# A change to a kernel

A Trainium2 kernel in raw Bass. Each change is traced through the code before it is run; then its result is given, and at the end why.

## The inputs

From the reference program:

~~~python
kernel_name = 'mk_decoder_postln_d2_seqx_r8_2d2056'
~~~

The reference program's inputs, by name, type and shape:

~~~text
x: float32 [2, 512, 128]
ctx_768: float32 [2, 77, 96]
mask_BxS_bf1: bool [2, 512]
mask_BxS2_bf1: bool [2, 77]
L0_attn_w_attn: float32 [128, 384]
L0_attn_w_proj: float32 [128, 128]
L0_xattn_Wq: float32 [128, 128]
L0_xattn_Wk: float32 [96, 128]
L0_xattn_Wv: float32 [96, 128]
L0_xattn_W_film_in: float32 [128, 256]
L0_xattn_b_film_in: float32 [256]
L0_xattn_W_film_out: float32 [128, 256]
L0_xattn_b_film_out: float32 [256]
L0_xattn_g_norm_in: float32 [128]
L0_xattn_b_norm_in: float32 [128]
L0_xattn_g_norm_out: float32 [128]
L0_xattn_b_norm_out: float32 [128]
L0_xattn_g_ffn: float32 [128]
L0_xattn_b_ffn: float32 [128]
L0_xattn_W1: float32 [128, 512]
L0_xattn_b1: float32 [512]
L0_xattn_W2: float32 [512, 128]
L0_xattn_b2: float32 [128]
L0_xattn_log_dt: float32 [128]
L0_xattn_A_re: float32 [128, 64]
L0_xattn_A_im: float32 [128, 64]
L0_xattn_C_re: float32 [128, 64]
L0_xattn_C_im: float32 [128, 64]
L0_xattn_D_skip: float32 [128]
L0_xattn_mod_gate: float32 []
L0_ffn_sim_matrix: float32 [128, 16]
L0_ffn_gates: float32 [16]
L0_ffn_q_proj: float32 [16, 128, 64]
L0_ffn_k_proj: float32 [16, 128, 64]
L0_ffn_v_proj: float32 [16, 128, 64]
L0_ffn_o_proj: float32 [16, 64, 128]
L1_attn_Wq: float32 [64, 128]
L1_attn_Wk: float32 [64, 128]
L1_attn_Wv: float32 [64, 128]
L1_attn_Qc: float32 [8, 64, 64]
L1_attn_Vc: float32 [8, 64, 128]
L1_attn_Wa_w: float32 [512, 128]
L1_attn_Wa_b: float32 [512]
L1_attn_Wo: float32 [128, 1024]
L1_attn_gamma: float32 [128]
L1_attn_beta: float32 [128]
L1_xattn_Wq: float32 [128, 128]
L1_xattn_bq: float32 [128]
L1_xattn_Wk: float32 [96, 128]
L1_xattn_bk: float32 [128]
L1_xattn_Wv: float32 [96, 128]
L1_xattn_bv: float32 [128]
L1_xattn_Wo: float32 [128, 128]
L1_xattn_bo: float32 [128]
L1_ffn_Wg: float32 [128, 16]
L1_ffn_W1: float32 [16, 128, 256]
L1_ffn_b1: float32 [16, 256]
L1_ffn_W11: float32 [16, 128, 256]
L1_ffn_b11: float32 [16, 256]
L1_ffn_W2: float32 [16, 256, 128]
L1_ffn_b2: float32 [16, 128]
L1_ffn_Ws1: float32 [128, 512]
L1_ffn_bs1: float32 [512]
L1_ffn_Ws11: float32 [128, 512]
L1_ffn_bs11: float32 [512]
L1_ffn_Ws2: float32 [512, 128]
L1_ffn_bs2: float32 [128]
~~~

## The kernel

This version passes the check below. Parts that the changes do not touch are left out, as marked.

~~~python
from contextlib import ExitStack
import numpy as np
import concourse.bass as bass
from concourse import mybir
F32 = mybir.dt.float32
BF16 = mybir.dt.bfloat16
U8 = mybir.dt.uint8
U32 = mybir.dt.uint32
ALU = mybir.AluOpType
ACT = mybir.ActivationFunctionType
AX = mybir.AxisListType
P = 128
B, T, C = 2, 512, 128
NT = B * T // P
HT = NT // B
BANKS = 8
F32R = mybir.dt.float32r
VERY_LOW = -3.0e38
def spread(ap, axis, shape):
    return ap.unsqueeze(axis).broadcast_to(shape)
def low_part(eng, low, x, high):
    return eng.tensor_tensor(low, x, high.bitcast(F32), ALU.subtract)
def three_passes(pe, out, weights, data, start, stop, **kw):
    for n, (w, d) in enumerate(((0, 0), (0, 1), (1, 0))):
        ins = pe.matmul(out, weights[w], data[d], start=(start and n == 0),
                        stop=(stop and n == 2), **kw)
# ... lines 27 to 29 left out
class Steps:
    def __init__(self, eng, sem, start):
        self.eng, self.sem, self.n = eng, sem, start
    def mark(self, ins):
        ins.then_inc(self.sem, 1)
        self.n += 1
    def wait(self):
        self.eng.wait_ge(self.sem, self.n)
    def __call__(self, ins):
        self.mark(ins)
        self.wait()
class Slot:
    def __init__(self, ps, filled, drained, use):
        self.ps, self.filled, self.drained, self.use = ps, filled, drained, use
    def claim(self, pe):
        if self.use > 1:
            pe.wait_ge(self.drained, self.use - 1)
    def ready(self, eng):
        eng.wait_ge(self.filled, self.use)
    def taken(self, eng):
        eng.wait_ge(self.drained, self.use)
class Ring:
    def __init__(self, core):
        self.core, self.uses = core, [0] * BANKS
    def plan(self, names, banks):
        out, at = {}, 0
        for name in names:
            k = banks[at % len(banks)]
            at += 1
            self.uses[k] += 1
            out[name] = Slot(self.core.bank[k], self.core.filled[k], self.core.drained[k], self.uses[k])
        return out
# ... lines 62 to 68 stand in the diff
        self.dve_step = self.sem("vector_step")
        self.act_step = self.sem("scalar_step")
        self.pool_step = self.sem("pool_step")
        self.count = {"dve": 0, "act": 0, "pool": 0}
        self.loaded = {}
        self.tiles = {}
        self.to_load = []
    def sem(self, name):
        return self.ctx.enter_context(self.nc.semaphore(name))
# ... lines 78 to 82 left out
    def tile(self, name, shape, dt=F32, ctx=None):
        return (ctx or self.ctx).enter_context(self.nc.sbuf_tensor(name, shape, dt))
    def resident(self, name, shape, dt=F32, ctx=None):
        self.tiles[name] = self.tile(name, shape, dt, ctx)
        return self.tiles[name]
# ... lines 88 to 95 left out
class Norm:
    def __init__(self, core):
        self.core = core
# ... lines 99 to 107 left out
    def dve(self, dve, step, src, dst, eps=1e-5):
# ... lines 109 to 113 left out
        step.wait()
        for i in range(HT):
            step.mark(dve.bn_aggr(self.mean_var[:, k, i], self.stats[:, k, i]))
        step.wait()
# ... lines 118 to 121 left out
        step(dve.scalar_tensor_tensor(root, square, 1.5, root, ALU.add, ALU.mult))
        for i in range(HT):
            step.mark(dve.tensor_scalar(dst[:, i], src[:, i], self.mean_var[:, k, i, 0:1], root[:, i:i + 1],
                                        ALU.subtract, ALU.mult))
    def act(self, act, step):
        k = self.on_act % 2
        self.on_act += 1
        act.wait_ge(self.variance_ready, self.on_act)
# ... lines 130 to 135 stand in the diff
    plan += [("x", x[:, HT * b:HT * b + HT], io["x"][b].rearrange("(i p) c -> p i c", p=P)) for b in range(B)]
    plan += [("lin", n, None, F32, None) for n in ("w_attn", "head_of", "causal", "head_block", "lin_w_proj")]
    plan += [("ssk", "modes", None, F32, None),
             ("ssk", "log_dt", [P, P], F32, io["log_dt"].partition_broadcast(P))]
    plan += [("ssk", n, None, F32, None) for n in ("ssk_phase", "lag_a", "lag_b")]
    plan += [("xa", "rows", [P, io["rows"].shape[0]], F32, io["rows"].partition_broadcast(P)),
             ("xa", "cols", None, F32, None)]
    plan += [("xa", n, None, F32, None)
             for n in ("xa_wq", "xa_wk", "xa_wv", "ctxT", "head4_of", "xa_wfilm", "film_bias", "xa_w1")]
    plan += [("xa", "xa_w2", [P, 4, P], F32, io["xa_w2"].rearrange("(j p) c -> p j c", p=P)),
             ("xa", "mask_ctx", [P, B, G], U8, io["mask_ctx"].partition_broadcast(P)),
             ("xa", "mask_text", None, U8, None)]
    plan += [("ea", "sim", None, F32, None), ("ea", "expert_row", None, BF16, io["expert_row"].bitcast(BF16)),
# ... lines 149 to 154 stand in the diff
            if group != "x" and own is place:
                shape, dt, _ = rest
                core.resident(name, shape or list(io[name].shape), dt, place)
    for name in ("taps", "kernel_re", "kernel_im"):
        core.resident(name, [P, LT, P], F32, core.early)
    core.resident("far", [P, P, LA], F32, core.early)
    core.resident("near", [P, P, LB], F32, core.early)
    send(core, [p if p[0] == "x" else (p[0], whole(core.tiles[p[1]]), io[p[1]] if p[4] is None else p[4])
                for p in plan])
def load_waves(core):
    plan = []
    for group, names in (("kernel_dft", ("cos_lag", "sin_lag")), ("dft", ("cos_half", "sin_half"))):
        for name in names:
            core.resident(name, [P, LT, T], F32, core.early)
            plan.append((group, core.tiles[name][:, :, :], core.io[name].rearrange("(l p) f -> p l f", p=P)))
    send(core, plan)
def whole(tile):
    return tile[tuple(slice(None) for _ in tile.shape)]
def late(core, plan, group, name, shape=None, dt=F32, src=None):
    src = core.io[name] if src is None else src
    core.resident(name, list(shape or src.shape), dt, core.late)
    plan.append((group, whole(core.tiles[name]), src))
def load_gated(core):
    io, plan = core.io, []
    for name in ("ga_vcT", "ga_wqv", "ga_wkk", "ga_wa", "restart"):
        late(core, plan, "ga", name)
# ... lines 181 to 191 stand in the diff
        if n == 0:
            for name, shape, dt in (("em_up", [P, NU, 2 * HE], F32), ("em_up_high", [P, NU, 2 * HE], F32R),
                                    ("em_up_low", [P, NU, 2 * HE], F32R), ("em_down", [P, NU, 2, P], F32)):
                core.resident(name, shape, dt, core.late)
        for name in ("em_up", "em_down"):
            plan.append((f"em_{n}", core.tiles[name][:, units], io[name][:, units]))
    send(core, plan)
def send(core, plan):
    counts = {}
    for group, _, _ in plan:
        counts[group] = counts.get(group, 0) + 16
    for group, n in counts.items():
        core.loaded[group] = (core.sem(f"{group}_loaded"), n)
    core.to_load += plan
def linear_attention(core, x, out):
    nc = core.nc
    H, D = 16, C // 16
    E = D + 1
    with ExitStack() as ctx:
        def sb(name, shape, dt=F32):
            return core.tile("lin_" + name, shape, dt, ctx)
        def sem(name):
            return ctx.enter_context(nc.semaphore("lin_" + name))
        w_attn, w_proj = core.tiles["w_attn"], core.tiles["lin_w_proj"]
        ident, causal = core.tiles["ident"], core.tiles["causal"]
        head_of, head_block = core.tiles["head_of"], core.tiles["head_block"]
        xT = sb("xT", [P, NT, P])
        qT = sb("qT", [P, NT, P])
        kT = sb("kT", [P, NT, P])
        k_rows = sb("k_rows", [P, NT, P])
        v_one = sb("v_one", [P, NT, H, E])
# ... lines 223 to 227 left out
        den = sb("den", [P, 2, H])
        y = sb("y", [P, 2, P])
        yT = sb("yT", [P, 2, P])
        res = sb("res", [P, NT, P])
        features = []
        for b in range(B):
            lo, hi = HT * b, HT * b + HT
            features += [(f"q{b}", qT[:, lo:hi], P), (f"k{b}", kT[:, lo:hi], P),
                         (f"ks{b}0", k_rows[:, lo:lo + 2], None), (f"ks{b}1", k_rows[:, lo + 2:hi], None)]
        plan = []
# ... lines 238 to 245 left out
        ring = core.ring.plan(plan, range(BANKS - 1))
        running = core.bank[BANKS - 1][:, 0:H * E]
        ones_ready = sem("ones_ready")
# ... lines 249 to 252 left out
        wide_ready = sem("wide_ready")
# ... lines 254 to 256 left out
        with nc.Block() as block:
# ... lines 258 to 261 left out
            def _(pe):
# ... lines 263 to 282 left out
                def weigh(g):
                    pe.wait_ge(elu_done, 4 * (g // HT) + 4)
                    pe.wait_ge(wide_ready, g + 1)
# ... lines 286 to 290 left out
                def gather(g):
# ... lines 292 to 294 left out
                    if g % HT:
                        pe.wait_ge(state_ready, g - g // HT)
                        pe.matmul(s.ps[:, 0:H * E], qT[:, g], state[:, g % 2], start=True, stop=False,
                                  skip_group_check=True)
# ... lines 299 to 304 left out
                    if g % HT < HT - 1:
                        if g == HT:
                            pe.wait_ge(state_ready, HT - 1)
                        pe.matmul(running, k_rows[:, g], v_one[:, g], start=(g % HT == 0), stop=True,
                                  skip_group_check=True).then_inc(summed, 1)
                def project(g):
# ... lines 311 to 313 left out
                    pe.transpose(s.ps[:, 0:P], y[:, g % 2], ident[:, :]).then_inc(s.filled, 1)
                    o.claim(pe)
                    s.taken(pe)
                    pe.matmul(o.ps[:, 0:P], yT[:, g % 2], w_proj[:, :], start=True, stop=True).then_inc(o.filled, 1)
# ... lines 318 to 326 left out
            def _(act):
                step = core.steps(act, "act")
                load_exp_and_log(act)
                for b in range(B):
                    s = ring[f"xT{b}"]
                    s.ready(act)
                    act.copy(xT[:, HT * b:HT * b + HT], s.ps[:, :]).then_inc(s.drained, 1)
                    for n in range(4 * b, 4 * b + 4):
# ... lines 335 to 343 left out
                        act.activation(exp_of[:, n % 2, 0:w], src, ACT.Exp).then_inc(elu_exp, 1)
# ... lines 345 to 347 left out
                        else:
                            ins.then_inc(k_rows_relu, 1)
                            act.wait_ge(ones_ready, 1)
# ... lines 351 to 356 left out
                for g in range(NT):
# ... lines 358 to 363 left out
                    act.copy(yT[:, g % 2], s.ps[:, 0:P]).then_inc(s.drained, 1)
# ... lines 365 to 368 left out
            def _(pool):
                pool.memset(v_one[:, :, :, D:E], 1.0).then_inc(ones_ready, 1)
                core.wait_loaded(pool, "lin")
                for g in range(NT):
# ... lines 373 to 377 left out
                    pool.tensor_tensor(q_wide[:, g % 2], spread(qT[:, g], 1, [P, H, P]),
                                       spread(head_of[:, :], 2, [P, H, P]), ALU.mult).then_inc(wide_ready, 1)
            @block.vector
            def _(dve):
                step = core.steps(dve, "dve")
                core.wait_loaded(dve, "x", "lin")
                rows = 0
                for n, (name, dst, _) in enumerate(features):
# ... lines 386 to 389 left out
                    else:
                        rows += 1
                        dve.wait_ge(k_rows_relu, rows)
# ... lines 393 to 411 left out
                def divide(g):
                    s = ring[f"y{g}"]
                    s.ready(dve)
                    num = s.ps[:, 0:H * E].rearrange("p (h e) -> p h e", e=E)
                    step(dve.tensor_scalar(den[:, g % 2], num[:, :, D], 1e-6, None, ALU.add))
                    step(dve.reciprocal(den[:, g % 2], den[:, g % 2]))
                    if g >= 2:
                        dve.wait_ge(ring[f"yT{g - 2}"].filled, ring[f"yT{g - 2}"].use)
                    dve.tensor_tensor(y[:, g % 2].rearrange("p (h d) -> p h d", h=H), num[:, :, 0:D],
                                      spread(den[:, g % 2], 2, [P, H, D]), ALU.mult).then_inc(s.drained, 1)
                def add(g):
# ... lines 423 to 425 left out
                    if g % HT == HT - 1:
                        s.taken(dve)
                        lo = g - HT + 1
# ... lines 429 to 444 left out
                step.wait()
                core.keep("dve", step)
NMODE, HD2, G = 64, 32, 77
# ... lines 448 to 452 left out
class StateSpaceKernel:
    def __init__(self, core, ctx):
        def sb(name, shape, dt=F32):
            return core.tile("ssk_" + name, shape, dt, ctx)
        def sem(name):
            return ctx.enter_context(core.nc.semaphore("ssk_" + name))
        self.core, self.t = core, core.tiles
        self.dt = sb("dt", [P, P])
        self.zr = sb("zr", [P, P])
        self.turn = sb("turn", [P, P])
# ... lines 463 to 467 left out
        self.whole = sb("whole", [P, P * LB])
# ... lines 469 to 482 left out
        shape = [P, P // 2, LA]
# ... lines 484 to 488 left out
    def exps_and_sines(self, act):
# ... lines 490 to 499 left out
        turn = float(2 * np.pi)
# ... lines 501 to 510 left out
    def fraction(self, dve, step, x, whole, offset=None):
# ... lines 512 to 515 left out
    def turns(self, dve, step):
        are, aim = self.t["modes"][:, 0], self.t["modes"][:, 1]
        turn, small = self.turn[:, :], self.small
# ... lines 519 to 527 left out
        shape, phase = [P, P, LB], self.t["ssk_phase"]
# ... lines 529 to 574 left out
        shape = [P, P, LB]
# ... lines 576 to 608 left out
def cross_attention_ssm(core, x, out):
    nc = core.nc
    t = core.tiles
    H = 4
    with ExitStack() as ctx:
        def sb(name, shape, dt=F32):
            return core.tile("xa_" + name, shape, dt, ctx)
        def sem(name):
            return ctx.enter_context(nc.semaphore("xa_" + name))
        ident = t["ident"]
        rows = {n: t["rows"][:, a:b] for n, (a, b) in core.rows.items()}
        bias = {n: t["cols"][:, a:b] for n, (a, b) in core.cols.items()}
        xT = sb("xT", [P, NT, P])
        qT = sb("qT", [P, NT, P])
        x_bias = qT
        k_wide = sb("k_wide", [P, B, H, G])
# ... lines 625 to 628 left out
        score = sb("score", [P, 2, H, G])
        left = sb("left", [P, 2, H, G])
        top = sb("top", [P, 2, 4, H, 8])
        prob = sb("prob", [P, 2, H, G])
# ... lines 633 to 645 left out
        plan = ["keys", "values"]
# ... lines 647 to 656 left out
        ring = core.ring.plan(plan, range(BANKS))
        consts_ready = sem("consts_ready")
        shifted = sem("shifted")
        exps = sem("exps")
# ... lines 661 to 665 left out
        x_bias_ready = sem("x_bias_ready")
        skip_ready = sem("skip_ready")
        part_ready, y_ready = sem("part_ready"), sem("y_ready")
# ... lines 669 to 674 left out
        with nc.Block() as block:
# ... lines 676 to 680 left out
            def _(pe):
# ... lines 682 to 743 left out
                def forth(b):
                    core.wait_loaded(pe, "dft")
                    pe.wait_ge(u_ready, b + 1)
                    for name, w in ((f"xr{b}", t["cos_half"]), (f"xi{b}", t["sin_half"])):
                        s = ring[name]
                        s.claim(pe)
                        for f in range(LT):
                            for i in range(LT):
                                ins = pe.matmul(s.ps[:, f * P:(f + 1) * P], w[:, i, f * P:(f + 1) * P],
                                                u[:, HT * b + i], start=(i == 0), stop=(i == LT - 1),
                                                skip_group_check=True)
                        ins.then_inc(s.filled, 1)
                def back(b):
# ... lines 757 to 759 left out
                    for l in range(LT):
                        for f in range(LT):
                            for w, src, first in ((t["cos_half"], yr, True), (t["sin_half"], yi, False)):
                                ins = pe.matmul(s.ps[:, l * P:(l + 1) * P], w[:, f, l * P:(l + 1) * P], src[:, f],
                                                start=(f == 0 and first), stop=(f == LT - 1 and not first),
                                                skip_group_check=True)
# ... lines 766 to 806 left out
                def exp(g):
                    act.wait_ge(shifted, g + 1)
                    act.activation(prob[:, g % 2], prob[:, g % 2], ACT.Exp).then_inc(exps, 1)
# ... lines 810 to 1022 left out
NE, HD = 16, 64
# ... lines 1024 to 1027 left out
        def sb(name, shape, dt=F32):
            return core.tile("ea_" + name, shape, dt, ctx)
        def sem(name):
            return ctx.enter_context(nc.semaphore("ea_" + name))
        ident = t["ident"]
        rows = {n: t["rows"][:, a:b] for n, (a, b) in core.rows.items()}
# ... lines 1034 to 1049 left out
        most = sb("most", [P, NT])
# ... lines 1051 to 1056 left out
        qT, kT = sb("qT", [HD, NT, P]), sb("kT", [HD, NT, P])
# ... lines 1058 to 1060 left out
        prob = sb("prob", [P, 2, HT * P])
        probT = sb("probT", [P, 2, HT, P])
# ... lines 1063 to 1065 left out
        plan = ["size"]
# ... lines 1067 to 1077 left out
        ring = core.ring.plan(plan, range(4, BANKS))
# ... lines 1079 to 1084 left out
        shifted, exps = sem("shifted"), sem("exps")
# ... lines 1086 to 1372 left out
def gated_attention(core, x, out):
    nc = core.nc
    t = core.tiles
    with ExitStack() as ctx:
        def sb(name, shape, dt=F32):
            return core.tile("ga_" + name, shape, dt, ctx)
        def sem(name):
            return ctx.enter_context(nc.semaphore("ga_" + name))
        ident = t["ident"]
        rows = {n: t["rows"][:, a:b] for n, (a, b) in core.rows.items()}
# ... lines 1383 to 1408 left out
        plan = ["vw0", "vw1"]
# ... lines 1410 to 1418 left out
        stage_banks = {"front": ["z", "q"], "mid": ["v0", "v1", "s0", "s1", "kt"], "back": ["y", "st"]}
# ... lines 1420 to 1422 left out
        ring = core.ring.plan(plan, range(BANKS))
        xn_ready = sem("xn_ready")
        ones_ready = sem("ones_ready")
# ... lines 1426 to 1433 left out
        exps = sem("exps")
# ... lines 1435 to 1441 left out
        with nc.Block() as block:
# ... lines 1443 to 1446 left out
            def _(pe):
# ... lines 1448 to 1474 left out
                def front(g):
                    s = ring[f"z_{g}"]
                    s.claim(pe)
                    for p in range(NP):
                        cols = slice(p * P, (p + 1) * P)
                        ins = pe.matmul(s.ps[:, cols], t["ga_wa"][:, cols], xT[:, g], start=True, stop=True,
                                        skip_group_check=True)
# ... lines 1482 to 1489 left out
                def mid(g):
# ... lines 1491 to 1500 left out
                    for n in range(2):
# ... lines 1502 to 1504 left out
                        for p in range(NP):
                            out_ = s.ps[:, p * P:(p + 1) * P]
                            pe.matmul(out_, k_mid[own, k, p], q_mid[own, k, p], start=True, stop=True,
                                      skip_group_check=True)
                            for e in (0, 2):
                                pe.matmul(out_[e * BLK:(e + 1) * BLK, (e + 1) * BLK:(e + 2) * BLK],
                                          k_in[own, k, p, e * BLK:(e + 1) * BLK],
                                          q_in[own, k, p, (e + 1) * BLK:(e + 2) * BLK], start=True, stop=True,
                                          skip_group_check=True)
# ... lines 1514 to 1553 left out
            def _(act):
                step = core.steps(act, "act")
                load_exp_and_log(act)
                for n in range(2):
                    s = ring[f"vw{n}"]
                    s.ready(act)
                    act.copy(vw[HC:2 * HC, 4 * n:4 * n + 4], s.ps[HC:2 * HC, :]).then_inc(s.drained, 1)
# ... lines 1561 to 1565 left out
                for b in range(B):
                    for name, dst in ((f"xT{b}", xT), (f"qv{b}", qvT), (f"k{b}", kT)):
                        s = ring[name]
                        s.ready(act)
                        act.copy(dst[:, half(b)], s.ps[:, :]).then_inc(s.drained, 1)
# ... lines 1571 to 1575 left out
                def front(g):
# ... lines 1577 to 1588 left out
                    act.copy(q[:, k], s.ps[:, :]).then_inc(s.drained, 1)
                    act.wait_ge(soft_capped, g + 1)
                    act.activation(soft[:, k], soft[:, k], ACT.Ln, bias=1.0).then_inc(soft_ready, 1)
                def decays(g):
# ... lines 1593 to 1600 left out
                    for dst, src, sign in ((q_mid, to_mid, 1.0), (k_mid, to_mid, -1.0), (q_in, cum, 1.0),
                                           (k_in, to_end, -1.0)):
                        act.activation(dst[:, k], src[:, k], ACT.Exp, scale=sign).then_inc(exps, 1)
                    act.activation(scale[:, g % 3], scale_log[:, k], ACT.Exp).then_inc(exps, 1)
                def mid(g):
# ... lines 1606 to 1610 left out
                    for n in range(2):
                        s = ring[f"v{n}_{g}"]
                        s.ready(act)
                        act.copy(v[:, k, 4 * n:4 * n + 4], s.ps[:, :]).then_inc(s.drained, 1)
# ... lines 1615 to 1617 left out
                    act.copy(k_rows[:, k], s.ps[:, :]).then_inc(s.drained, 1)
# ... lines 1619 to 1636 left out
            def _(pool):
                step = core.steps(pool, "pool")
                pool.memset(ones[:, :], 1.0).then_inc(ones_ready, 1)
# ... lines 1640 to 1645 left out
                def logs(g):
                    k = g % 2
                    pool.wait_ge(cum_ready, g + 1)
                    if g >= 2:
                        pool.wait_ge(exps, 5 * (g - 1))
# ... lines 1651 to 1655 left out
                    pool.tensor_tensor(e, c, spread(c[:, :, BLK - 1], 2, shape), ALU.subtract).then_inc(logs_ready, 1)
# ... lines 1657 to 1663 left out
                    pool.tensor_tensor(sl[:, :, AFTER:AFTER + NB], spread(sl[:, :, WHOLE], 2, [P, NP, NB]),
                                       sl[:, :, BEFORE + 1:WHOLE + 1], ALU.subtract).then_inc(logs_ready, 1)
                def copy(g):
                    k = g % 2
                    pool.wait_ge(products, 8 * g + 4)
                    pool.tensor_copy(k_two[:, k, :, 1], k_in[:, k, :, BLK:2 * BLK]).then_inc(copies, 1)
                    pool.tensor_copy(q_two[:, k, :, 0], q_in[:, k, :, 2 * BLK:3 * BLK]).then_inc(copies, 1)
# ... lines 1671 to 1682 left out
            def _(dve):
                step = core.steps(dve, "dve")
                core.wait_loaded(dve, "ga")
                for b in range(B):
                    hb = half(b)
                    core.norm.dve(dve, step, x[:, hb], xn[:, hb])
                    step.wait()
# ... lines 1690 to 1707 left out
                def scan(g):
                    k = g % 2
                    dve.wait_ge(soft_ready, g + 1)
                    if g >= 2:
                        dve.wait_ge(exps, 5 * (g - 1))
                    flat = "p h c -> p (h c)"
                    dve.tensor_tensor_scan(cum[:, k].rearrange(flat), t["restart"][:, :], soft[:, k].rearrange(flat),
                                           0.0, ALU.mult, ALU.subtract).then_inc(cum_ready, 1)
# ... lines 1716 to 1720 left out
                def decay(g):
# ... lines 1722 to 1726 left out
                    for n, (dst, src) in enumerate(((q_in, q[:, k]), (k_in, kn), (q_mid, q[:, k]), (k_mid, kn))):
                        dve.wait_ge(exps, 5 * g + (3, 4, 1, 2)[n])
                        dve.tensor_tensor(dst[:, k], dst[:, k], src, ALU.mult).then_inc(products, 1)
                    dve.wait_ge(exps, 5 * g + 5)
# ... lines 1731 to 1801 left out
                    last(g)
                    if g in (HT + 1, NT - 1):
                        hb = half(g // (NT - 1))
                        core.norm.dve(dve, step, res[:, hb], out[:, hb])
                step.wait()
                core.keep("dve", step)
def cross_attention(core, x, out):
# ... lines 1809 to 1817 stand in the diff
        def sem(name):
            return ctx.enter_context(nc.semaphore("ca_" + name))
        ident = t["ident"]
        rows = {n: t["rows"][:, a:b] for n, (a, b) in core.rows.items()}
        bias = {n: t["cols"][:, a:b] for n, (a, b) in core.cols.items()}
# ... lines 1823 to 1838 stand in the diff
                out += [("score", g + 2)] if g + 2 < NT else []
                out += [("turn", g + 1)] if g + 1 < NT else []
# ... lines 1841 to 1860 stand in the diff
                core.issue_loads(sp)
            @block.tensor
            def _(pe):
                core.wait_loaded(pe, "ca")
                s = ring["keys"]
                s.claim(pe)
                pe.matmul(s.ps[:, 0:B * G], t["ca_wk"][:, :], t["ctxT"][:, :, :], start=True,
                          stop=True).then_inc(s.filled, 1)
                s = ring["values"]
                s.claim(pe)
                for b in range(B):
# ... lines 1872 to 1878 stand in the diff
                        ins = pe.transpose(s.ps[:, i * P:(i + 1) * P], x[:, HT * b + i], ident[:, :])
                    ins.then_inc(s.filled, 1)
                    s.taken(pe)
                    s = ring[f"q{b}"]
                    s.claim(pe)
                    pe.matmul(s.ps[:, :], t["ca_wq"][:, :], xT[:, half(b)], start=True,
# ... lines 1885 to 1903 stand in the diff
                    s.claim(pe)
# ... lines 1905 to 1925 stand in the diff
            @block.scalar
            def _(act):
                step = core.steps(act, "act")
                load_exp_and_log(act)
                for b in range(B):
                    s = ring[f"xT{b}"]
                    s.ready(act)
                    act.copy(xT[:, half(b)], s.ps[:, :]).then_inc(s.drained, 1)
                    s = ring[f"q{b}"]
                    s.ready(act)
                    act.activation(qT[:, half(b)], s.ps[:, :].rearrange("p (i t) -> p i t", i=HT), ACT.Identity,
# ... lines 1937 to 1943 stand in the diff
                    for n in range(4):
                        s = ring[f"t{n}_{g}"]
                        s.ready(act)
                        act.copy(probT[:, g % 2, 4 * n:4 * n + 4], s.ps[0:G, :]).then_inc(s.drained, 1)
                exp(0)
# ... lines 1949 to 2026 stand in the diff
                    if g % HT == HT - 1:
                        s.taken(dve)
                        hb = half(g // HT)
                        core.norm.dve(dve, step, res[:, hb], out[:, hb])
                def split(n):
# ... lines 2032 to 2044 stand in the diff
                        split(g - 2)
                add(NT - 1)
                step.wait()
                core.keep("dve", step)
HE = 256
NU = NE + 2
EM_UNITS = 6
EM_LOADS = [slice(e, e + EM_UNITS) for e in range(0, NU, EM_UNITS)]
def expert_mlp(core, x, out):
    nc = core.nc
    t = core.tiles
    with ExitStack() as ctx:
        def sb(name, shape, dt=F32):
            return core.tile("em_" + name, shape, dt, ctx)
        def sem(name):
            return ctx.enter_context(nc.semaphore("em_" + name))
        ident = t["ident"]
        rows = {n: t["rows"][:, a:b] for n, (a, b) in core.rows.items()}
# ... lines 2063 to 2077 left out
        units = [(b, e) for b in range(B) for e in range(NU)]
        N = len(units)
        plan = []
# ... lines 2081 to 2088 left out
        ring = core.ring.plan(plan, range(BANKS))
        shifted, exps = sem("shifted"), sem("exps")
        gate_ready = sem("gate_ready")
        x_bias_ready = sem("x_bias_ready")
        ones_ready = sem("ones_ready")
# ... lines 2094 to 2098 left out
        with nc.Block() as block:
# ... lines 2100 to 2103 left out
            def _(pe):
# ... lines 2105 to 2118 left out
                def up(n):
                    b, e = units[n]
                    if n < NU and n % EM_UNITS == 0:
                        core.wait_loaded(pe, f"em_{n // EM_UNITS}")
                        pe.wait_ge(core.split_ready, n // EM_UNITS + 1)
# ... lines 2124 to 2130 left out
                def down(n):
# ... lines 2132 to 2136 left out
                    for i in range(HT):
                        for j in range(2):
                            ins = pe.matmul(s.ps[:, i * P:(i + 1) * P], hidden[:, n % 2, j, i],
                                            t["em_down"][:, e, j], start=(j == 0), stop=(j == 1),
                                            skip_group_check=True)
# ... lines 2142 to 2165 left out
            def _(act):
                step = core.steps(act, "act")
                load_exp_and_log(act)
                for b in range(B):
                    s = ring[f"xT{b}"]
                    s.ready(act)
                    act.copy(xT[:, half(b)], s.ps[:, :]).then_inc(s.drained, 1)
                act.wait_ge(shifted, 1)
                act.activation(gate[:, :, 0:NE], gate[:, :, 0:NE], ACT.Exp).then_inc(exps, 1)
                def weigh(n):
# ... lines 2176 to 2178 left out
                    if n == 0:
                        act.wait_ge(ones_ready, 1)
# ... lines 2181 to 2187 left out
                for n, (b, e) in enumerate(units):
                    if n == 1:
                        for half_ in range(B):
                            s = ring[f"gateT{half_}"]
                            s.ready(act)
                            act.copy(gateT[:, half(half_)], s.ps[0:NE, :]).then_inc(s.drained, 1)
# ... lines 2194 to 2213 left out
            def _(pool):
                pool.memset(gate[:, :, NE:NU], 1.0).then_inc(ones_ready, 1)
                for b in range(B):
                    pool.tensor_tensor(acc[:, half(b)], x[:, half(b)], spread(rows["bs2"], 1, [P, HT, P]),
                                       ALU.add).then_inc(x_bias_ready, 1)
# ... lines 2219 to 2227 left out
            def _(dve):
                step = core.steps(dve, "dve")
                core.wait_loaded(dve, "em")
                for b in range(B):
                    ring[f"xT{b}"].taken(dve)
                    step(dve.tensor_copy(x_high[:, half(b)], xT[:, half(b)]))
                    low_part(dve, x_low[:, half(b)], xT[:, half(b)], x_high[:, half(b)]).then_inc(x_split, 1)
# ... lines 2235 to 2245 left out
                step.wait()
                dve.tensor_tensor(gt, logit[:, :], spread(best[:, :, 0], 2, cube), ALU.subtract).then_inc(shifted, 1)
# ... lines 2248 to 2250 left out
                dve.wait_ge(exps, 1)
                step.wait()
# ... lines 2253 to 2269 left out
                dve.wait_ge(x_bias_ready, B)
# ... lines 2271 to 2282 left out
                step.wait()
# ... lines 2284 to 2296 left out
    for n, _ in names:
# ... lines 2298 to 2300 left out
def program(nc, io, out):
    with ExitStack() as ctx:
        core = Core(nc, ctx, io)
        core.norm = Norm(core)
        core.rows, core.cols = places(ROWS, ROW_SIZE, P), places(COLS, COL_SIZE, 1)
        x = [core.tile(f"x{n}", [P, NT, P]) for n in range(2)]
        core.experts = ctx.enter_context(ExitStack())
        core.early = ctx.enter_context(ExitStack())
# ... lines 2309 to 2325 left out
        with nc.Block() as block:
            @block.sync
            def _(sp):
                for sem, n in core.loaded.values():
# ... lines 2330 to 2387 left out
def kernel(**inputs):
# ... lines 2389 to 2391 left out
    arrays, io = {}, {}
    for name, a in lay_out(inputs).items():
        a = np.ascontiguousarray(a)
        arrays[f"in_{name}"] = a
        io[name] = nc.dram_tensor(f"in_{name}", a.shape, mybir.dt.from_np(a.dtype), kind="ExternalInput").ap()
# ... lines 2397 to 2400 left out
~~~

## The check

Each version is built for the chip and then run in the instruction-level simulator with its race detector on. The run must end, and the outputs must be finite and agree with the reference within bounds. A version can fail by a data race, a semaphore race, a deadlock, NaN or inf, wrong values, a read of memory that it has not written, or a refusal by the build. The simulator fills memory that was never written with NaN and refuses most reads of bytes that still belong to an earlier tile.

## Change 1, to the kernel above

~~~diff
--- before.py
+++ after.py
@@ -62,7 +62,8 @@
 class Core:
     def __init__(self, nc, ctx, io):
         self.nc, self.ctx, self.io = nc, ctx, io
-        self.bank = [ctx.enter_context(nc.psum_tensor(f"bank{k}", [P, 512], F32)) for k in range(BANKS)]
+        self.banks = ctx.enter_context(nc.psum_tensor("banks", [P, BANKS, 512], F32))
+        self.bank = [self.banks[:, k] for k in range(BANKS)]
         self.filled = [self.sem(f"bank{k}_filled") for k in range(BANKS)]
         self.drained = [self.sem(f"bank{k}_drained") for k in range(BANKS)]
         self.ring = Ring(self)
@@ -130,6 +131,7 @@
         step(act.activation(self.log[:, k], self.var[:, k], ACT.Ln))
         act.activation(self.root[:, k], self.log[:, k], ACT.Exp, scale=-0.5).then_inc(self.root_ready, 1)
 KEPT = ("ident", "rows", "cols", "head_of", "ctxT")
+CROSS = ("ca_wk", "ca_wv", "ca_wq", "ca_wo")
 def load_all(core, x):
     io = core.io
     plan = [("lin", "ident", None, F32, None)]
@@ -149,6 +151,8 @@
              ("ea", "expert_pair", None, BF16, io["expert_pair"].bitcast(BF16)), ("ea", "causal_bias", None, F32, None),
              ("ea", "w_qkv", None, F32, None),
              ("ea", "w_o", [P, NE // 2, P], F32, io["w_o"].rearrange("(j e) d c -> (e d) j c", e=2))]
+    for name in CROSS:
+        core.resident(name, list(io[name].shape))
     for place in (core.ctx, core.experts, core.early):
         for group, name, *rest in plan:
             own = core.ctx if name in KEPT else core.experts if group == "ea" else core.early
@@ -181,11 +185,10 @@
     late(core, plan, "ga", "ga_qc", [HC, NP, 2 * HC])
     late(core, plan, "ga", "ga_wo", [HV, NH, P], src=io["ga_wo"].rearrange("(h v) c -> v h c", v=HV))
     late(core, plan, "ga", "causal_bits", [P, NP, P], U32)
+    plan += [("ca", whole(core.tiles[name]), io[name]) for name in CROSS]
     send(core, plan)
 def load_last(core):
     io, plan = core.io, []
-    for name in ("ca_wk", "ca_wv", "ca_wq", "ca_wo"):
-        late(core, plan, "ca", name)
     for name in ("em_wg", "em_b2"):
         late(core, plan, "em", name)
     for n, units in enumerate(EM_LOADS):
@@ -1809,9 +1812,9 @@
     nc = core.nc
     t = core.tiles
     H, D = 16, C // 16
-    E = D + 1
     CLAMP = 10000.0
-    PARTS = [(0, 6), (6, 12), (12, 16)]
+    STRIPS, SH = 4, 4
+    SW = P // STRIPS
     with ExitStack() as ctx:
         def sb(name, shape, dt=F32):
             return core.tile("ca_" + name, shape, dt, ctx)
@@ -1823,16 +1826,19 @@
         xT = sb("xT", [P, NT, P])
         qT = sb("qT", [P, NT, P])
         keys = sb("keys", [P, B, G])
-        k_wide = sb("k_wide", [P, B, H, G])
-        v_one = sb("v_one", [G, B, H, E])
-        prob = sb("prob", [P, 2, H, G])
+        strip_head = sb("strip_head", [P, SH])
+        k_strip = sb("k_strip", [P, B, SH, G])
+        v_pad = sb("v_pad", [G, B, STRIPS, SH, SW])
+        one_pad = sb("one_pad", [G, SH, SW])
+        prob = sb("prob", [P, 3, STRIPS, SH * G])
         most = sb("most", [P, 2, H])
         probT = sb("probT", [G, 2, H, P])
-        den = sb("den", [P, 2, H])
-        y = sb("y", [P, 2, P])
+        den = sb("den", [P, 2, P])
         yT = sb("yT", [P, 2, P])
         x_bias = sb("x_bias", [P, NT, P])
         res = sb("res", [P, NT, P])
+        SCORE_BANKS = range(STRIPS)
+        scored = core.banks[:, 0:STRIPS, 0:SH * G]
         def order():
             out = [("score", 0), ("score", 1), ("turn", 0)]
             for g in range(NT):
@@ -1841,20 +1847,26 @@
                 out += [("sum", g)]
                 out += [("project", g - 1)] if g else []
             return out + [("project", NT - 1)]
-        stage_banks = {"score": ["s0", "s1", "s2"], "turn": ["t0", "t1", "t2", "t3"], "sum": ["o"],
-                       "project": ["yT", "w"]}
+        stage_banks = {"score": [], "turn": ["t0", "t1", "t2", "t3"], "sum": ["o"], "project": ["w"]}
         plan = ["keys", "values", "xT0", "q0", "xT1", "q1"]
         for stage, g in order():
             plan += [f"{n}_{g}" for n in stage_banks[stage]]
-        ring = core.ring.plan(plan, range(BANKS))
+        ring = core.ring.plan(plan, range(STRIPS, BANKS))
         core.split_ready = core.sem("split_ready")
         high_ready = sem("high_ready")
-        ones_ready = sem("ones_ready")
-        wide_ready = sem("wide_ready")
+        pads_zeroed, ones_ready = sem("pads_zeroed"), sem("ones_ready")
+        strips_ready = sem("strips_ready")
+        scores_ready, scores_clipped = sem("scores_ready"), sem("scores_clipped")
+        most_ready = sem("most_ready")
         shifted, exps = sem("shifted"), sem("exps")
+        y_ready = sem("y_ready")
         x_bias_ready = sem("x_bias_ready")
         def half(b):
             return slice(HT * b, HT * b + HT)
+        def strip(r):
+            return slice(SW * r, SW * r + SW)
+        def heads(ap):
+            return ap.rearrange("p r (j g) -> p (r j) g", g=G)
         with nc.Block() as block:
             @block.sync
             def _(sp):
@@ -1872,7 +1884,7 @@
                     ins = pe.matmul(s.ps[0:G, b * P:(b + 1) * P], t["ctxT"][:, b], t["ca_wv"][:, :], start=True,
                                     stop=True, skip_group_check=True)
                 ins.then_inc(s.filled, 1)
-                for b in range(B):
+                def queries(b):
                     s = ring[f"xT{b}"]
                     s.claim(pe)
                     for i in range(HT):
@@ -1885,19 +1897,21 @@
                               stop=True).then_inc(s.filled, 1)
                 def score(g):
                     ring[f"q{g // HT}"].taken(pe)
-                    pe.wait_ge(wide_ready, g // HT + 1)
-                    for n, (lo, hi) in enumerate(PARTS):
-                        s = ring[f"s{n}_{g}"]
-                        s.claim(pe)
-                        pe.matmul(s.ps[:, 0:(hi - lo) * G], qT[:, g], k_wide[:, g // HT, lo:hi], start=True,
-                                  stop=True).then_inc(s.filled, 1)
+                    pe.wait_ge(strips_ready, g // HT + 1)
+                    if g:
+                        pe.wait_ge(scores_clipped, g)
+                    for r in SCORE_BANKS:
+                        ins = pe.matmul(core.bank[r][:, 0:SH * G], qT[strip(r), g], k_strip[strip(r), g // HT],
+                                        start=True, stop=True)
+                        ins.then_inc(scores_ready, 1)
                 def turn(g):
                     pe.wait_ge(exps, g + 1)
+                    p = heads(prob[:, g % 3])
                     for n in range(4):
                         s = ring[f"t{n}_{g}"]
                         s.claim(pe)
                         for i in range(4):
-                            ins = pe.transpose(s.ps[0:G, i * P:(i + 1) * P], prob[:, g % 2, 4 * n + i], ident[:, :])
+                            ins = pe.transpose(s.ps[0:G, i * P:(i + 1) * P], p[:, 4 * n + i], ident[:, :])
                         ins.then_inc(s.filled, 1)
                 def total(g):
                     s = ring[f"o_{g}"]
@@ -1905,21 +1919,23 @@
                     if g == 0:
                         pe.wait_ge(ones_ready, 1)
                         ring["values"].taken(pe)
-                    for h in range(H):
-                        if h % 4 == 0:
-                            ring[f"t{h // 4}_{g}"].taken(pe)
-                        ins = pe.matmul(s.ps[:, h * E:(h + 1) * E], probT[:, g % 2, h], v_one[:, g // HT, h],
-                                        start=True, stop=True, skip_group_check=True)
+                    for r in range(STRIPS):
+                        ring[f"t{r}_{g}"].taken(pe)
+                    for side in range(2):
+                        for j in range(SH):
+                            for r in range(STRIPS):
+                                w = one_pad[:, j] if side else v_pad[:, g // HT, r, j]
+                                ins = pe.matmul(s.ps[strip(r), side * P:(side + 1) * P], w,
+                                                probT[:, g % 2, SH * r + j], start=(j == 0), stop=(j == SH - 1),
+                                                skip_group_check=True)
                     ins.then_inc(s.filled, 1)
                 def project(g):
-                    ring[f"o_{g}"].taken(pe)
-                    s = ring[f"yT_{g}"]
-                    s.claim(pe)
-                    pe.transpose(s.ps[:, 0:P], y[:, g % 2], ident[:, :]).then_inc(s.filled, 1)
-                    s.taken(pe)
+                    pe.wait_ge(y_ready, g + 1)
                     s = ring[f"w_{g}"]
                     s.claim(pe)
                     pe.matmul(s.ps[:, 0:P], yT[:, g % 2], t["ca_wo"][:, :], start=True, stop=True).then_inc(s.filled, 1)
+                for b in range(B):
+                    queries(b)
                 stages = {"score": score, "turn": turn, "sum": total, "project": project}
                 for stage, g in order():
                     stages[stage](g)
@@ -1937,7 +1953,7 @@
                                    bias=bias["bq"]).then_inc(s.drained, 1)
                 def exp(g):
                     act.wait_ge(shifted, g + 1)
-                    act.activation(prob[:, g % 2], prob[:, g % 2], ACT.Exp).then_inc(exps, 1)
+                    act.activation(prob[:, g % 3], prob[:, g % 3], ACT.Exp).then_inc(exps, 1)
                 def turn(g):
                     if g >= 2:
                         ring[f"o_{g - 2}"].ready(act)
@@ -1949,78 +1965,89 @@
                 exp(1)
                 turn(0)
                 for g in range(NT):
+                    if g + 2 < NT:
+                        exp(g + 2)
                     if g + 1 < NT:
                         turn(g + 1)
-                    if g:
-                        s = ring[f"yT_{g - 1}"]
-                        s.ready(act)
-                        act.copy(yT[:, (g - 1) % 2], s.ps[:, 0:P]).then_inc(s.drained, 1)
-                    if g + 2 < NT:
-                        exp(g + 2)
                     if g == HT:
                         core.norm.act(act, step)
-                s = ring[f"yT_{NT - 1}"]
-                s.ready(act)
-                act.copy(yT[:, (NT - 1) % 2], s.ps[:, 0:P]).then_inc(s.drained, 1)
                 core.norm.act(act, step)
                 core.keep("act", step)
             @block.gpsimd
             def _(pool):
-                pool.memset(v_one[:, :, :, D:E], 1.0).then_inc(ones_ready, 1)
-                ring["keys"].taken(pool)
-                for b in range(B):
-                    pool.tensor_tensor(k_wide[:, b], spread(keys[:, b], 1, [P, H, G]),
-                                       spread(t["head_of"][:, :], 2, [P, H, G]), ALU.mult).then_inc(wide_ready, 1)
+                pool.memset(v_pad[:, :, :, :, :], 0.0).then_inc(pads_zeroed, 1)
+                pool.memset(one_pad[:, :, :], 0.0).then_inc(pads_zeroed, 1)
+                pool.wait_ge(pads_zeroed, 2)
+                for j in range(SH):
+                    ins = pool.memset(one_pad[:, j, j * D:(j + 1) * D], 1.0)
+                ins.then_inc(ones_ready, 1)
+                def shift(g):
+                    pool.wait_ge(most_ready, g + 1)
+                    p = heads(prob[:, g % 3])
+                    pool.tensor_tensor(p, p, spread(most[:, g % 2], 2, [P, H, G]), ALU.subtract).then_inc(shifted, 1)
+                def low(n):
+                    pool.wait_ge(high_ready, n + 1)
+                    units = EM_LOADS[n]
+                    low_part(pool, t["em_up_low"][:, units], t["em_up"][:, units],
+                             t["em_up_high"][:, units]).then_inc(core.split_ready, 1)
+                shift(0)
+                shift(1)
                 for b in range(B):
                     pool.tensor_tensor(x_bias[:, half(b)], x[:, half(b)], spread(rows["bo"], 1, [P, HT, P]),
                                        ALU.add).then_inc(x_bias_ready, 1)
-                for n, units in enumerate(EM_LOADS):
-                    pool.wait_ge(high_ready, n + 1)
-                    low_part(pool, t["em_up_low"][:, units], t["em_up"][:, units],
-                             t["em_up_high"][:, units]).then_inc(core.split_ready, 1)
+                    shift(2 + b)
+                for g in range(4, NT):
+                    shift(g)
+                for n in range(len(EM_LOADS)):
+                    low(n)
             @block.vector
             def _(dve):
                 step = core.steps(dve, "dve")
                 core.wait_loaded(dve, "ca")
+                step(dve.tensor_reduce(strip_head[:, :], t["head_of"][:, :].rearrange("p (r j) -> p j r", r=STRIPS),
+                                       AX.X, ALU.add))
                 s = ring["keys"]
                 s.ready(dve)
                 dve.tensor_scalar(keys[:, :, :].rearrange("p b g -> p (b g)"), s.ps[:, 0:B * G], bias["bk"],
                                   float(D) ** -0.5, ALU.add, ALU.mult).then_inc(s.drained, 1)
-                s = ring["values"]
-                s.ready(dve)
-                for b in range(B):
-                    ins = dve.tensor_tensor(v_one[:, b, :, 0:D],
-                                            s.ps[0:G, b * P:(b + 1) * P].rearrange("p (h d) -> p h d", h=H),
-                                            rows["bv"][0:G].rearrange("p (h d) -> p h d", h=H), ALU.add)
-                    if b == 0:
-                        step.mark(ins)
-                    else:
-                        ins.then_inc(s.drained, 1)
+                s.taken(dve)
+                for b in range(B):
+                    dve.tensor_tensor(k_strip[:, b], spread(keys[:, b], 1, [P, SH, G]),
+                                      spread(strip_head[:, :], 2, [P, SH, G]), ALU.mult).then_inc(strips_ready, 1)
+                def values():
+                    s = ring["values"]
+                    s.ready(dve)
+                    dve.wait_ge(pads_zeroed, 1)
+                    for b in range(B):
+                        v = s.ps[0:G, b * P:(b + 1) * P].rearrange("p (r j d) -> p j r d", r=STRIPS, j=SH)
+                        bv = rows["bv"][0:G].rearrange("p (r j d) -> p j r d", r=STRIPS, j=SH)
+                        for j in range(SH):
+                            ins = dve.tensor_tensor(v_pad[:, b, :, j, j * D:(j + 1) * D], v[:, j], bv[:, j], ALU.add)
+                            if b == B - 1 and j == SH - 1:
+                                ins.then_inc(s.drained, 1)
+                            else:
+                                step.mark(ins)
+                    step.wait()
                 def soften(g):
-                    k = g % 2
+                    k = g % 3
+                    if g >= 3:
+                        ring[f"t3_{g - 3}"].ready(dve)
+                    dve.wait_ge(scores_ready, STRIPS * (g + 1))
+                    dve.tensor_scalar(prob[:, k], scored, -CLAMP, CLAMP, ALU.max, ALU.min).then_inc(scores_clipped, 1)
+                    dve.wait_ge(scores_clipped, g + 1)
                     if g >= 2:
-                        ring[f"t3_{g - 2}"].ready(dve)
-                    for n, (lo, hi) in enumerate(PARTS):
-                        s = ring[f"s{n}_{g}"]
-                        s.ready(dve)
-                        dve.tensor_scalar(prob[:, k, lo:hi].rearrange("p h g -> p (h g)"), s.ps[:, 0:(hi - lo) * G],
-                                          -CLAMP, CLAMP, ALU.max, ALU.min).then_inc(s.drained, 1)
-                    for n in range(len(PARTS)):
-                        ring[f"s{n}_{g}"].taken(dve)
-                    step(dve.tensor_reduce(most[:, k], prob[:, k], AX.X, ALU.max))
-                    dve.tensor_tensor(prob[:, k], prob[:, k], spread(most[:, k], 2, [P, H, G]),
-                                      ALU.subtract).then_inc(shifted, 1)
+                        dve.wait_ge(shifted, g - 1)
+                    dve.tensor_reduce(most[:, g % 2], heads(prob[:, k]), AX.X, ALU.max).then_inc(most_ready, 1)
                 def divide(g):
                     k = g % 2
                     s = ring[f"o_{g}"]
                     s.ready(dve)
+                    step(dve.reciprocal(den[:, k], s.ps[:, P:2 * P]))
                     if g >= 2:
-                        ring[f"yT_{g - 2}"].ready(dve)
-                    num = s.ps[:, 0:H * E].rearrange("p (h e) -> p h e", e=E)
-                    step(dve.reciprocal(den[:, k], num[:, :, D]))
-                    dve.tensor_tensor(y[:, k].rearrange("p (h d) -> p h d", h=H), num[:, :, 0:D],
-                                      spread(den[:, k], 2, [P, H, D]), ALU.mult).then_inc(s.drained, 1)
+                        ring[f"w_{g - 2}"].ready(dve)
+                    dve.tensor_tensor(yT[:, k], s.ps[:, 0:P], den[:, k], ALU.mult).then_inc(y_ready, 1)
                 def add(g):
+                    dve.wait_ge(y_ready, g + 1)
                     s = ring[f"w_{g}"]
                     s.ready(dve)
                     dve.tensor_tensor(res[:, g], s.ps[:, 0:P], x_bias[:, g], ALU.add).then_inc(s.drained, 1)
@@ -2032,13 +2059,15 @@
                     core.wait_loaded(dve, f"em_{n}")
                     dve.tensor_copy(t["em_up_high"][:, EM_LOADS[n]], t["em_up"][:, EM_LOADS[n]]
                                     ).then_inc(high_ready, 1)
-                dve.wait_ge(x_bias_ready, B)
+                values()
                 soften(0)
                 soften(1)
                 for g in range(NT):
                     if g + 2 < NT:
                         soften(g + 2)
                     divide(g)
+                    if g == 1:
+                        dve.wait_ge(x_bias_ready, B)
                     if g:
                         add(g - 1)
                     if 2 <= g < 2 + len(EM_LOADS):
~~~

### Trace

1. Hunks in order.
- `Core`: one PSUM tensor `banks` [P, 8, 512] replaces eight tensors; `bank[k]` is a slice of it.
- `CROSS`, `load_all`: the four `ca_` weights become residents of `core.ctx`.
- `load_gated`, `load_last`: their loads move one list earlier, under group `ca`.
- Constants and tiles: `k_strip`, `v_pad`, `one_pad`, `strip_head`, three `prob` slots, `den` [P, 2, P]; `y` is gone.
- Plan: scores leave the ring for banks 0 to 3; the ring covers banks 4 to 7; `yT` leaves the stages.
- Semaphores: `pads_zeroed`, `strips_ready`, `scores_ready`, `scores_clipped`, `most_ready` and `y_ready` are new.
- PE: `score` by row strips, `turn` from `g % 3`, `total` transposed, `project` on `y_ready`.
- ACT: `exp` on `g % 3`, no `yT` copies.
- Pool: pads, `shift`, bias, `low`.
- DVE: `strip_head`, `k_strip`, `values`, `soften`, `divide`, `add`.

2. PSUM layout. One bank is 512 fp32 = 2 KiB, so `self.banks[:, k]` is exactly bank k, and eight of them fill 16 KiB. The space is what it was.

3. Weights. Are the `ca_` tiles filled before use? `core.resident(name, list(io[name].shape))` makes them, `plan += [("ca", whole(...), io[name])...]` queues the DMAs, and `send` sets the count to 64. PE and DVE both call `core.wait_loaded(..., "ca")`. The name and count agree. Each tile costs 512 B if it is 128 columns wide, about 2 KiB more during the early stages; a total cannot be formed from the printed lines.

4. Stage tiles, per partition: `k_wide` 9856 B gives way to `k_strip` 2464 B; `prob` grows from 9856 to 14784 B; `v_pad` is 4096 B against 1152; `one_pad` 512 B; `den` grows by 896 B and `y` returns 1024 B. The sum is close to even, so no space fault follows.

5. Score operands. `strip_head` [P, 4] sums `head_of` over r, so partition p has a one at j = (p // 8) % 4. For r = 1, PE takes `qT[32:64, g]` and `k_strip[32:64, b]` (4 × 77 = 308 columns) and writes bank 1. Do different row strips share a bank? No: r selects the bank, which meets the row-tile rule of the Trainium skill's "PSUM — Partial Sum Buffer". Column 4r + j of `heads` is head 4r + j, as `turn` wants.

6. Score handshake. Per g the four matmuls add 4 to `scores_ready`, and DVE waits for `STRIPS * (g + 1)`: 4, 8, ..., 32. The multi-bank read `scored` [P, 4, 308] matches `prob[:, k]`; reading several banks in one instruction is stated in "Advanced Engine Details and Errata". `scores_clipped` reaches g before `score(g)` rewrites the banks: `if g: pe.wait_ge(scores_clipped, g)`. That pair is ordered. Whether an earlier stage's use of banks 0 to 3 is ordered rests on the Block boundary, whose lines do not show a rule here.

7. `prob` and `most`. `soften(3)` rewrites slot 0 after `ring["t3_0"].ready(dve)`, which follows all transposes of tile 0, since matmuls complete in order. `soften(2)` rewrites `most[:, 0]` after `shifted >= 1`, when Pool has read it for g = 0. `shift(g)` waits for `most_ready >= g + 1`, itself after the clip. `exp(g)` waits for `shifted`. No cycle appears: Pool issues shift 0, 1, 2, 3 with only bias work between.

8. Pads. Does `values()` write before the zeroing? `dve.wait_ge(pads_zeroed, 1)` stands ahead of it, and the first increment belongs to `v_pad`. The ones go in after `pads_zeroed >= 2`, and PE waits for `ones_ready`. The last `values` write increments drained, which PE takes in `total(0)`. Uninitialised pad columns are ruled out.

9. `total`. Output partitions `strip(r)`, weights [77, 32], data [77, 128]: each quadrant of the bank finishes side 0 (j = 0..3) before side 1 starts. The side 1 start clears bits over the bank in that quadrant but leaves data, and side 0 is complete, so its sum survives. Channel 32r + 8j + d is the right row. Denominators land in columns 128 to 255, strictly positive because of the exponentials.

10. Now the ring handshake for `o`. Bank order from `range(4, 8)`: keys 4, values 5, xT0 6, q0 7, xT1 4, q1 5. `turn 0` takes t0..t3 = 6, 7, 4, 5. In g = 0: `turn 1` takes 6, 7, 4, 5, then `o_0` takes 6. In g = 1: `turn 2` takes t0_2 = 7, t1_2 = 4, t2_2 = 5, t3_2 = 6.
So `t3_2` is the next user of bank 6 after `o_0`. Its `s.claim(pe)` waits for `drained[6] >= use - 1`, which counts one drain for `o_0`.

11. Who increments drained for `o_0`? The old `divide` ended with `.then_inc(s.drained, 1)`. The new one has `step(dve.reciprocal(den[:, k], s.ps[:, P:2 * P]))`, which increments the step semaphore, and `dve.tensor_tensor(yT[:, k], s.ps[:, 0:P], den[:, k], ALU.mult).then_inc(y_ready, 1)`. Neither touches `s.drained`. Could another place supply it? `add` rebinds `s = ring[f"w_{g}"]` and drains only the `w` slot. ACT drains xT, q and t slots. PE increments only `filled`. Pool has no drain. The kernel and the diff together show the whole section, so none is hidden.

12. Following the values. With U the use number of `o_0` on bank 6, `t3_2` has U + 1 and waits for U. The consumers xT0, t0_0 and t0_1 bring `drained[6]` to U - 1, and it stays there. PE stops at `t3_2` in `turn(2)`. ACT completes t0_2 to t2_2, then waits for `t3_2` filled. DVE finishes `divide(0)` and `soften(3)`, whose scores were issued before `turn 2`, then waits in `divide(1)` for `o_1`, which PE issues only after `turn(2)`. Pool completes shift(3) and waits for `most_ready` 5. No engine can release another.

13. Remaining handshakes. `project` reads `yT` after `y_ready`, and `yT[:, k]` is rewritten after `w_{g-2}` is filled. These are sound but come too late to matter. The first claims of the stage (xT1 behind keys, q1 behind values) need drains that exist: PE claims q1 only after values is drained, and DVE's `values()` waits for `pads_zeroed` alone, so it is reached.

14. Weighing. The missing drain of every `o` slot stops PE at the claim for `t3_2` on every schedule. The early-stage SBUF growth is a possible build refusal without a total to support it, and the bank 0 to 3 reuse across stages is only a possible race. The forecast is a deadlock, met at bank 6 in the third `turn`.

Verdict before the run: it deadlocks (chance of passing: 3 in 100).

### Result

The version deadlocked.

~~~text
DeadlockException: Deadlock detected!
simulate(): machine quiescent with 24 timeline(s) still parked — deadlock:
  core 0 I-5153: parked on SemWait { wait: SyncWait { sync_type: semaphore, id: 114, ant_name: Some("bank6_drained"), wait_mode: sem_ge_imm, wait_value: Some(47), wait_reg: None }, receive_overhead_ns: 29 }
  core 0 I-5616: parked on SemWait { wait: SyncWait { sync_type: semaphore, id: 106, ant_name: Some("bank6_filled"), wait_mode: sem_ge_imm, wait_value: Some(48), wait_reg: None }, receive_overhead_ns: 8 }
  core 0 I-5698: parked on SemWait { wait: SyncWait { sync_type: semaphore, id: 213, ant_name: Some("ca_most_ready"), wait_mode: sem_ge_imm, wait_value: Some(5), wait_reg: None }, receive_overhead_ns: 35 }
[cut]
~~~

## Trying a fix

Steps 10 to 12 already found this fault. With U = 47, `t3_2` has use 48: the wait for `bank6_drained` 47 is its claim, `bank6_filled` 48 is ACT waiting for it, and `ca_most_ready` 5 is Pool. The remaining parked timelines are cut.

~~~diff
--- before.py
+++ after.py
@@ -1860,5 +1860,4 @@
         most_ready = sem("most_ready")
         shifted, exps = sem("shifted"), sem("exps")
-        y_ready = sem("y_ready")
         x_bias_ready = sem("x_bias_ready")
         def half(b):
@@ -1931,5 +1930,5 @@
                     ins.then_inc(s.filled, 1)
                 def project(g):
-                    pe.wait_ge(y_ready, g + 1)
+                    ring[f"o_{g}"].taken(pe)
                     s = ring[f"w_{g}"]
                     s.claim(pe)
@@ -2046,7 +2045,7 @@
                     if g >= 2:
                         ring[f"w_{g - 2}"].ready(dve)
-                    dve.tensor_tensor(yT[:, k], s.ps[:, 0:P], den[:, k], ALU.mult).then_inc(y_ready, 1)
+                    dve.tensor_tensor(yT[:, k], s.ps[:, 0:P], den[:, k], ALU.mult).then_inc(s.drained, 1)
                 def add(g):
-                    dve.wait_ge(y_ready, g + 1)
+                    ring[f"o_{g}"].taken(dve)
                     s = ring[f"w_{g}"]
                     s.ready(dve)
~~~

The last read of every `o` slot now increments its drained count, so `t3_2` gets 47 and later claims follow. The same increment says that `yT` is written, and both former waits on `y_ready` take it. Later drains of a bank come after the next claim, hence after the counted one, so no semaphore race is expected. Later DVE work that the deadlock hid, such as `add` and the second norm, remains a modest risk. Chance of passing: 86 in 100.

The patched version passed the check.

The run confirms that the missing drain was the only fault the check met; the patched version was not run on a chip. The patch cures it and keeps the strips, pads and transposed sum. It gives up only the private `y_ready`, whose increment sat on the same instruction. In `add`, `ring[f"o_{g}"].taken(dve)` adds nothing to `s.ready(dve)`, since PE fills `w_g` after that drain.

## Why change 1 failed

The deciding rule is in the code: `claim` counts one drain per earlier use of the bank, so each planned slot whose bank is claimed again owes one `drained` increment. Before the change, the multiply at the end of `divide` gave it for every `o` slot. A chip would hang too: the Trainium skill's "Debugging Trainium Hangs" names unsatisfiable semaphore waits as a cause (not run).

The trace in hindsight. The forecast was right. Step 11 decided it by finding no drain for `o_0`; steps 10 and 12 placed the stop.

Step 11 is false in "PE increments only `filled`": PE also increments `scores_ready`, four times per tile. Step 13 is false in "waits for `pads_zeroed` alone": `values()` first calls `s.ready(dve)` on the values slot. Neither alters the result.

Step 6 rested on the Block boundary, and step 3 could not total the space. The patched version has the same tiles and score banks; it built and ran without a reported race, which settles both doubts for the checker only.

To carry over. When a change moves a consumer's completion signal in a shared bank ring to a private semaphore, find the next slot that claims each bank concerned, and check that every earlier slot that its claim counts still gets its `drained` increment.
